# A change to a kernel

A Trainium2 kernel in Tile for eight cores. Each change is traced through the code before it is run; then its result is given, and at the end why.

## The inputs

From the reference program:

~~~python
kernel_name = 'mk_prb_d1_jaxref_r8_3fcf5b'
~~~

The reference program's inputs, by name, type and shape, before any split over the cores:

~~~text
L0_attn_x: bfloat16 [2, 512, 512]
L0_attn_Wq: bfloat16 [4096, 512]
L0_attn_Wk: bfloat16 [1024, 512]
L0_attn_Wv: bfloat16 [1024, 512]
L0_attn_Wo: bfloat16 [512, 4096]
L0_ffn_router_w: bfloat16 [512, 16]
L0_ffn_router_b: bfloat16 [16]
L0_ffn_router_bias: bfloat16 [16]
L0_ffn_ew1: bfloat16 [16, 512, 128]
L0_ffn_eb1: bfloat16 [16, 128]
L0_ffn_ew2: bfloat16 [16, 512, 128]
L0_ffn_eb2: bfloat16 [16, 128]
L0_ffn_ew3: bfloat16 [16, 128, 512]
L0_ffn_eb3: bfloat16 [16, 512]
L0_ffn_sw1: bfloat16 [512, 256]
L0_ffn_sb1: bfloat16 [256]
L0_ffn_sw2: bfloat16 [512, 256]
L0_ffn_sb2: bfloat16 [256]
L0_ffn_sw3: bfloat16 [256, 512]
L0_ffn_sb3: bfloat16 [512]
~~~

## The kernel

This version passes the check below.

~~~python
import numpy as np
import ml_dtypes
import concourse.bass as bass
import concourse.tile as tile
from concourse import mybir
FP32 = mybir.dt.float32
BF16 = mybir.dt.bfloat16
ACT = mybir.ActivationFunctionType
ALU = mybir.AluOpType
AX = mybir.AxisListType
PSUM = bass.MemoryType.PSUM
G4 = ("core_b", "hbm")
def input_shard_spec():
    return {
        "L0_attn_x": ("core_a", None, None),
        "L0_attn_Wq": (G4, None),
        "L0_attn_Wk": (G4, None),
        "L0_attn_Wv": (G4, None),
        "L0_attn_Wo": (None, G4),
        "L0_ffn_ew1": (G4, None, None),
        "L0_ffn_eb1": (G4, None),
        "L0_ffn_ew2": (G4, None, None),
        "L0_ffn_eb2": (G4, None),
        "L0_ffn_ew3": (G4, None, None),
        "L0_ffn_eb3": (G4, None),
        "L0_ffn_sw1": (None, G4),
        "L0_ffn_sb1": (G4,),
        "L0_ffn_sw2": (None, G4),
        "L0_ffn_sb2": (G4,),
        "L0_ffn_sw3": (G4, None),
    }
def _rope_tables(T=512, D=128):
    inv = 1.0 / 500000.0 ** (np.arange(0, D, 2, dtype=np.float32) / D)
    wavelen = 2.0 * np.pi / inv
    low_wl, high_wl = 1024 / 1.0, 1024 / 4.0
    inv_scaled = np.where(wavelen > low_wl, inv / 8.0, inv)
    smooth = (1024 / wavelen - 1.0) / (4.0 - 1.0)
    smoothed = (1.0 - smooth) / 8.0 * inv + smooth * inv
    med = (wavelen <= low_wl) & (wavelen >= high_wl)
    f = np.where(med, smoothed, inv_scaled).astype(np.float32)
    ang = np.arange(T, dtype=np.float32)[None, :] * f[:, None]
    c, s = np.cos(ang), np.sin(ang)
    return np.concatenate([c, c], 0), np.concatenate([s, -s], 0)
def kernel(tc, ins, outs):
    nc = tc.nc
    out = outs[0]
    T, H = 512, 512
    i_ = {k.replace("L0_attn_", "").replace("L0_ffn_", ""): v for k, v in ins.items()}
    cos, sin = _rope_tables()
    const = np.concatenate([np.eye(128, dtype=np.float32), cos, sin], 1).astype(ml_dtypes.bfloat16)
    cdram = nc.inline_tensor(const, name="rope_and_identity")
    gdram = nc.dram_tensor("gate_rows", [16, 512], BF16)
    pid = nc.sync.partition_id()
    from contextlib import ExitStack
    with ExitStack() as ctx:
        P1 = ctx.enter_context(tc.tile_pool(name="sb1", bufs=1))
        W2 = ctx.enter_context(tc.tile_pool(name="work", bufs=3))
        PG = ctx.enter_context(tc.tile_pool(name="psg", bufs=3, space=PSUM))
        PS = ctx.enter_context(tc.tile_pool(name="pss", bufs=3, space=PSUM))
        PO = ctx.enter_context(tc.tile_pool(name="pso", bufs=2, space=PSUM))
        cst = P1.tile([128, 128 + 2 * 512], BF16, name="cst")
        x_sb = P1.tile([128, 4, H], BF16, name="x_sb")
        ew1 = P1.tile([128, 4, 4, 128], BF16, name="ew1")
        ew2 = P1.tile([128, 4, 4, 128], BF16, name="ew2")
        ew3 = P1.tile([128, 4, H], BF16, name="ew3")
        sw12 = P1.tile([128, 4, 128], BF16, name="sw12")
        sw3x = P1.tile([128, H], BF16, name="sw3x")
        rw = P1.tile([128, 4, 16], BF16, name="rw")
        rb = P1.tile([128, 2, 16], BF16, name="rb")
        bia = P1.tile([128, 128], BF16, name="bia")
        wkT = P1.tile([128, 4, 256], BF16, name="wkT")
        wvT = P1.tile([128, 4, 256], BF16, name="wvT")
        wqT = [P1.tile([128, 4, 512], BF16, name=f"wqT{k}") for k in range(2)]
        woT = P1.tile([128, 8, H], BF16, name="woT")
        ident = cst[:, 0:128]
        cosT = cst[:, 128:640]
        sinT = cst[:, 640:1152]
        xr = i_["x"][0].rearrange("(n p) h -> p n h", p=128)
        nc.scalar.dma_start(out=x_sb[:, 2:4, :], in_=xr[:, 2:4, :])
        nc.scalar.dma_start(out=cst[:, 0:128], in_=cdram[:, 0:128])
        nc.sync.dma_start(out=x_sb[:, 0, :], in_=xr[:, 0, :])
        nc.sync.dma_start(out=x_sb[:, 1, :], in_=xr[:, 1, :])
        nc.sync.dma_start_transpose(out=wvT[:], in_=i_["Wv"][:, :])
        nc.sync.dma_start(out=rw[:], in_=i_["router_w"].rearrange("(n p) e -> p n e", p=128))
        nc.sync.dma_start_transpose(out=wkT[:], in_=i_["Wk"][:, :])
        nc.sync.dma_start(out=cst[:, 128:], in_=cdram[:, 128:])
        nc.sync.dma_start_transpose(out=wqT[0][:], in_=i_["Wq"][0:512, :])
        nc.sync.dma_start_transpose(out=wqT[1][:], in_=i_["Wq"][512:1024, :])
        nc.gpsimd.dma_start(out=rb[:, 0, :], in_=i_["router_b"].rearrange("(o e) -> o e", o=1).to_broadcast([128, 16]))
        nc.gpsimd.dma_start(out=rb[:, 1, :], in_=i_["router_bias"].rearrange("(o e) -> o e", o=1).to_broadcast([128, 16]))
        nc.gpsimd.memset(bia[:], 0.0)
        nc.gpsimd.dma_start(out=bia[0:4, :], in_=i_["eb1"][:, :])
        nc.gpsimd.dma_start(out=bia[4:8, :], in_=i_["eb2"][:, :])
        nc.gpsimd.dma_start(out=bia[8:9, 0:64], in_=i_["sb1"].rearrange("(o e) -> o e", o=1))
        nc.gpsimd.dma_start(out=bia[8:9, 64:128], in_=i_["sb2"].rearrange("(o e) -> o e", o=1))
        nc.gpsimd.memset(sw3x[64:128, :], 0.0)
        nc.sync.dma_start(out=sw12[:, :, 0:64], in_=i_["sw1"].rearrange("(n p) e -> p n e", p=128))
        nc.sync.dma_start(out=sw12[:, :, 64:128], in_=i_["sw2"].rearrange("(n p) e -> p n e", p=128))
        nc.sync.dma_start(out=ew1[:], in_=i_["ew1"].rearrange("e (n p) i -> p e n i", p=128))
        nc.sync.dma_start(out=ew2[:], in_=i_["ew2"].rearrange("e (n p) i -> p e n i", p=128))
        nc.sync.dma_start(out=ew3[:], in_=i_["ew3"].rearrange("e p h -> p e h"))
        nc.sync.dma_start_transpose(out=woT[:], in_=i_["Wo"][:, :])
        nc.sync.dma_start(out=sw3x[0:64, :], in_=i_["sw3"][:, :])
        nc.sync.dma_start(out=sw3x[64:68, :], in_=i_["eb3"][:, :])
        nc.sync.dma_start(out=sw3x[68:69, :], in_=i_["sb3"].rearrange("(o e) -> o e", o=1))
        V = nc.vector
        stats = P1.tile([128, 4, 6], FP32, name="stats")
        mv = P1.tile([128, 4, 2], FP32, name="mv")
        rstd = P1.tile([128, 4], FP32, name="rstd")
        xn = P1.tile([128, 4, H], BF16, name="xn")
        xnT = P1.tile([128, 4, T], BF16, name="xnT")
        eps = P1.tile([128, 1], FP32, name="eps")
        warm = P1.tile([128, 1], FP32, name="warm")
        kT = P1.tile([128, 2, T], BF16, name="kT")
        qT = P1.tile([128, 8, T], BF16, name="qT")
        vv = P1.tile([128, 4, 2, 129], BF16, name="vv")
        shx = P1.tile([128, T], BF16, name="shx")
        gx = P1.tile([16, T], BF16, name="gx")
        gb = P1.tile([128, 4, T], BF16, name="gb")
        gate = P1.tile([128, 4, 16], BF16, name="gate")
        bT = P1.tile([128, 16], FP32, name="bT")
        bTh = P1.tile([128, 16], FP32, name="bTh")
        OT = P1.tile([128, 8, T], BF16, name="OT")
        gT = P1.tile([128, 4, T], BF16, name="gT")
        rl = P1.tile([128, 8, 2, 2, 1], FP32, name="rl")
        nc.vector.memset(eps[:], 1e-5)
        nc.scalar.activation(warm[:], eps[:], ACT.Sqrt)
        nc.gpsimd.memset(vv[:, :, :, 128:129], 1.0)
        nc.gpsimd.memset(shx[64:128, :], 0.125)
        fill0 = nc.gpsimd.to_reg(0.0)
        fillm = nc.gpsimd.to_reg(-3.0e38)
        onef = P1.tile([128, 1], FP32, name="onef")
        V.memset(onef[:], 1.0)
        scale = 1.0 / np.sqrt(128.0)
        OFF = [0, 512, 1024, 896]
        PT = {}
        def evac(o, i, eng):
            if eng == "v":
                nc.vector.tensor_copy(o, i)
            else:
                nc.scalar.copy(o, i)
        def tblocks(dst, srcs, eng):
            ps = PG.tile([128, len(srcs), 128], BF16, tag="g", name="psT")
            for j, s in enumerate(srcs):
                nc.tensor.transpose(ps[:, j, :], s, ident)
            evac(dst, ps[:], eng)
        def layernorm():
            with tc.high_priority():
                for i in range(4):
                    V.bn_stats(stats[:, i, :], x_sb[:, i, :])
                    V.bn_aggr(mv[:, i, :], stats[:, i, :])
                    nc.scalar.activation(rstd[:, i:i + 1], mv[:, i, 1:2], ACT.Sqrt, bias=eps[:])
                    V.reciprocal(rstd[:, i:i + 1], rstd[:, i:i + 1])
                    V.tensor_scalar(xn[:, i, :], x_sb[:, i, :], mv[:, i, 0:1], rstd[:, i:i + 1], ALU.subtract, ALU.mult)
                nc.scalar.activation(warm[:], rstd[:, 3:4], ACT.Exp, scale=0.0)
        def x_trans(tb, eng):
            with tc.high_priority():
                tblocks(xnT[:, :, tb * 128:(tb + 1) * 128], [xn[:, tb, n * 128:(n + 1) * 128] for n in range(4)], eng)
        def proj_rope(dst, wT, c0):
            ps = PG.tile([128, T], FP32, tag="g", name="ps_qk")
            for hb in range(4):
                nc.tensor.matmul(ps[:], wT[:, hb, c0:c0 + 128], xnT[:, hb, :], start=hb == 0, stop=hb == 3)
            raw = W2.tile([128, T], BF16, name="raw")
            m1 = W2.tile([128, T], BF16, name="m1")
            m2 = W2.tile([128, T], BF16, name="m2")
            nc.scalar.copy(raw[:], ps[:])
            nc.gpsimd.tensor_tensor(m1[:], raw[:], cosT, ALU.mult)
            V.tensor_tensor(m2[0:64, :], raw[64:128, :], sinT[64:128, :], ALU.mult)
            V.tensor_tensor(m2[64:128, :], raw[0:64, :], sinT[0:64, :], ALU.mult)
            V.tensor_tensor(dst, m1[:], m2[:], ALU.add)
        def Kp(kv):
            proj_rope(kT[:, kv, :], wkT, kv * 128)
        def Qp(h):
            proj_rope(qT[:, h, :], wqT[h // 4], (h % 4) * 128)
        def Vp(tb, eng):
            ps = PG.tile([128, 2, 128], FP32, tag="g", name="ps_v")
            for hb in range(4):
                nc.tensor.matmul(ps[:], xnT[:, hb, tb * 128:(tb + 1) * 128], wvT[:, hb, :], start=hb == 0, stop=hb == 3)
            evac(vv[:, tb, :, 0:128], ps[:], eng)
        def router_mm(psr, tb):
            for hb in range(4):
                nc.tensor.matmul(psr[:, tb, :], xnT[:, hb, tb * 128:(tb + 1) * 128], rw[:, hb, :], start=hb == 0, stop=hb == 3)
        def router_vec(psr):
            R = lambda nm, *s: P1.tile([128, *s], FP32, name=nm)
            lg, sc, ky, m16a, m16b = R("lg", 4, 16), R("sc", 4, 16), R("ky", 4, 16), R("m16a", 4, 16), R("m16b", 4, 16)
            mx, sm, gm, gm2, gk = R("mx", 4, 1), R("sm", 4, 1), R("gm", 4, 4), R("gm2", 4, 4), R("gk", 4, 4)
            mx2 = R("mx2", 4, 1)
            tie = P1.tile([128, 16], FP32, name="tie")
            nc.gpsimd.iota(tie[:], pattern=[[1, 16]], base=0, channel_multiplier=0, allow_small_or_imprecise_dtypes=True)
            b16 = lambda a: a.to_broadcast([128, 4, 16])
            fe = lambda a: a.rearrange("p t (g e) -> p (t g) e", g=4)
            V.tensor_tensor(lg[:], psr[:], rb[:, 0:1, :].to_broadcast([128, 4, 16]), ALU.add)
            V.tensor_reduce(mx[:, :, 0], lg[:], AX.X, ALU.max)
            V.tensor_tensor(lg[:], lg[:], b16(mx[:]), ALU.subtract)
            nc.scalar.activation(sc[:], lg[:], ACT.Exp)
            V.tensor_reduce(sm[:, :, 0], sc[:], AX.X, ALU.add)
            V.reciprocal(sm[:], sm[:])
            V.tensor_tensor(sc[:], sc[:], b16(sm[:]), ALU.mult)
            V.tensor_tensor(sc[:], sc[:], rb[:, 1:2, :].to_broadcast([128, 4, 16]), ALU.add)
            V.scalar_tensor_tensor(ky[:], tie[:].rearrange("p (o e) -> p o e", o=1).to_broadcast([128, 4, 16]), -(2.0 ** -20), sc[:], ALU.mult, ALU.add)
            V.tensor_reduce(gm[:].rearrange("p t g -> p (t g)"), fe(ky[:]), AX.X, ALU.max)
            V.tensor_reduce(mx[:, :, 0], gm[:], AX.X, ALU.max)
            V.tensor_tensor(gk[:], gm[:], mx[:].to_broadcast([128, 4, 4]), ALU.is_equal)
            V.tensor_tensor(m16b[:], ky[:], b16(mx[:]), ALU.is_equal)
            V.scalar_tensor_tensor(gm2[:], gk[:], -1e30, gm[:], ALU.mult, ALU.add)
            V.tensor_reduce(mx2[:, :, 0], gm2[:], AX.X, ALU.max)
            V.scalar_tensor_tensor(m16b[:], m16b[:], -1e30, ky[:], ALU.mult, ALU.add)
            V.tensor_tensor(gk[:], gm[:], mx2[:].to_broadcast([128, 4, 4]), ALU.is_lt)
            V.scalar_tensor_tensor(fe(m16b[:]), gk[:].rearrange("p t (g o) -> p (t g) o", o=1).to_broadcast([128, 16, 4]), -1e30, fe(m16b[:]), ALU.mult, ALU.add)
            V.tensor_reduce(mx2[:, :, 0], m16b[:], AX.X, ALU.max)
            V.tensor_tensor(m16a[:], ky[:], b16(mx2[:]), ALU.is_ge)
            V.tensor_tensor(fe(m16a[:]), fe(m16a[:]), gk[:].rearrange("p t (g o) -> p (t g) o", o=1).to_broadcast([128, 16, 4]), ALU.is_gt)
            V.scalar_tensor_tensor(gate[:], m16a[:], 0.5, sc[:], ALU.mult, ALU.mult)
        def gate_trans():
            psg = PG.tile([16, 4, 128], BF16, tag="g", name="psgT")
            for tb in range(4):
                nc.tensor.transpose(psg[:, tb, :], gate[:, tb, :], ident)
            V.tensor_copy(gx[:], psg[:].rearrange("p a b -> p (a b)"))
            nc.sync.dma_start(out=gdram[:, :], in_=gx[:])
            own = gdram[bass.ds((pid % 4) * 4, 4), :]
            nc.sync.dma_start(out=gb[:], in_=own.rearrange("(o e) t -> o e t", o=1).to_broadcast([128, 4, 512]))
            nc.sync.dma_start(out=shx[64:68, :], in_=own)
        def bias_trans():
            psb = PG.tile([128, 128], BF16, tag="g", name="psbT")
            nc.tensor.transpose(psb[:], bia[:], ident)
            V.tensor_copy(bT[:], psb[:, 0:16])
            V.tensor_scalar(bTh[:], bT[:], 0.5, None, ALU.mult)
        def S(h):
            kv = h // 4
            pt = W2.tile([128, 1280], BF16, tag="pt", name="pt", bufs=3)
            PT[h] = pt
            for blk in ((0,), (1, 3), (2,)):
                ps = PS.tile([128, 512], FP32, tag="s", name="ps_s")
                o = 0
                for sb in blk:
                    n = 512 - sb * 128
                    nc.tensor.matmul(ps[:, o:o + n], kT[:, kv, sb * 128:(sb + 1) * 128], qT[:, h, sb * 128:512], start=True, stop=True)
                    o += n
                nc.scalar.activation(pt[:, OFF[blk[0]]:OFF[blk[0]] + o], ps[:, 0:o], ACT.Exp, scale=float(scale))
                for sb in blk:
                    o = OFF[sb]
                    nc.gpsimd.affine_select(pt[:, o:o + 128], pt[:, o:o + 128], pattern=[[1, 128]], compare_op=ALU.is_ge, fill=fill0, base=0, channel_multiplier=-1)
        ON = {}
        def PV(h):
            on = W2.tile([128, 4, 128], BF16, tag="on", name="on")
            ON[h] = on
            for j, tbs in enumerate(((0, 1), (2, 3))):
                po = PO.tile([128, 2, 129], FP32, tag="o", name="po")
                for k, tb in enumerate(tbs):
                    for sb in range(tb + 1):
                        o = OFF[sb] + (tb - sb) * 128
                        nc.tensor.matmul(po[:, k, :], PT[h][:, o:o + 128], vv[:, sb, h // 4, :], start=sb == 0, stop=sb == tb)
                V.reciprocal(rl[:, h, j], po[:, :, 128:129])
                V.tensor_tensor(on[:, 2 * j:2 * j + 2], po[:, :, 0:128], rl[:, h, j].to_broadcast([128, 2, 128]), ALU.mult)
        def OTt(h, eng="a"):
            tblocks(OT[:, h, :].rearrange("p (a b) -> p a b", a=4), [ON[h][:, tb, :] for tb in range(4)], eng)
        def softmax_ok_count():
            ok = P1.tile([128, 32], FP32, name="ok")
            cnt = P1.tile([128, 1], FP32, name="cnt")
            nok = P1.tile([1, 1], mybir.dt.int32, name="nok")
            r = rl[:].rearrange("p a b c d -> p (a b c d)")
            V.tensor_scalar(ok[:], r, 1e-30, None, ALU.is_gt)
            V.scalar_tensor_tensor(ok[:], r, 1e28, ok[:], ALU.is_lt, ALU.mult)
            V.tensor_reduce(cnt[:], ok[:], AX.X, ALU.add)
            def finish():
                pc = PG.tile([1, 1], FP32, tag="g", name="pc")
                nc.tensor.matmul(pc[:], cnt[:], onef[:], start=True, stop=True)
                V.tensor_copy(nok[:], pc[:])
                return nok
            return finish
        def attention_true_max():
            sc = P1.tile([128, 512], FP32, name="f_sc")
            pb = P1.tile([128, 512], BF16, name="f_p")
            pT = P1.tile([128, 4, 128], BF16, name="f_pT")
            nm = P1.tile([128, 1], FP32, name="f_nm")
            ll = P1.tile([128, 1], FP32, name="f_l")
            for kv in range(2):
                with tc.For_i(kv * 4, kv * 4 + 4, 1) as h:
                    for tb in range(4):
                        n = (tb + 1) * 128
                        ts = slice(tb * 128, n)
                        ps = PG.tile([128, 512], FP32, tag="g", name="f_ps")
                        nc.tensor.matmul(ps[:, 0:n], qT[:, bass.ds(h, 1), ts].rearrange("p o t -> p (o t)"), kT[:, kv, 0:n], start=True, stop=True)
                        nc.scalar.mul(sc[:, 0:n], ps[:, 0:n], float(scale))
                        nc.gpsimd.affine_select(sc[:, ts], sc[:, ts], pattern=[[-1, 128]], compare_op=ALU.is_ge, fill=fillm, base=0, channel_multiplier=1)
                        V.tensor_reduce(nm[:], sc[:, 0:n], AX.X, ALU.max)
                        V.tensor_scalar(nm[:], nm[:], -1.0, None, ALU.mult)
                        nc.scalar.activation(pb[:, 0:n], sc[:, 0:n], ACT.Exp, bias=nm[:], accum_out=ll[:])
                        V.reciprocal(ll[:], ll[:])
                        V.tensor_scalar(pb[:, 0:n], pb[:, 0:n], ll[:], None, ALU.mult)
                        pt = PG.tile([128, 4, 128], BF16, tag="g", name="f_pt")
                        for sb in range(tb + 1):
                            nc.tensor.transpose(pt[:, sb, :], pb[:, sb * 128:(sb + 1) * 128], ident)
                        nc.scalar.copy(pT[:, 0:tb + 1, :], pt[:, 0:tb + 1, :])
                        po = PG.tile([128, 128], FP32, tag="g", name="f_po")
                        for sb in range(tb + 1):
                            nc.tensor.matmul(po[:], vv[:, sb, kv, 0:128], pT[:, sb, :], start=sb == 0, stop=sb == tb)
                        V.tensor_copy(OT[:, bass.ds(h, 1), ts].rearrange("p o t -> p (o t)"), po[:])
        MV = {}
        def moe1(e):
            p1 = PG.tile([128, T], FP32, tag="g", name="p1")
            for hb in range(4):
                nc.tensor.matmul(p1[:], ew1[:, e, hb, :], xnT[:, hb, :], start=hb == 0, stop=hb == 3)
            th = W2.tile([128, T], BF16, name="th")
            u = W2.tile([128, T], BF16, name="u")
            v = W2.tile([128, T], BF16, name="v")
            MV[e] = v
            nc.scalar.activation(th[:], p1[:], ACT.Tanh, bias=bTh[:, e:e + 1], scale=0.5)
            V.scalar_tensor_tensor(v[:], p1[:], bT[:, e:e + 1], gb[:, e, :], ALU.add, ALU.mult)
            V.scalar_tensor_tensor(u[:], th[:], 1.0, v[:], ALU.add, ALU.mult)
            MV[e] = u
        def moe2(e):
            p2 = PG.tile([128, T], FP32, tag="g", name="p2")
            for hb in range(4):
                nc.tensor.matmul(p2[:], ew2[:, e, hb, :], xnT[:, hb, :], start=hb == 0, stop=hb == 3)
            V.scalar_tensor_tensor(gT[:, e, :], p2[:], bT[:, 4 + e:5 + e], MV[e][:], ALU.add, ALU.mult)
        def shared():
            psh = PG.tile([128, T], FP32, tag="g", name="psh")
            for hb in range(4):
                nc.tensor.matmul(psh[:], sw12[:, hb, :], xnT[:, hb, :], start=hb == 0, stop=hb == 3)
            th = W2.tile([64, T], BF16, name="ths")
            u = W2.tile([64, T], BF16, name="us")
            hs2 = W2.tile([64, T], BF16, name="hs2")
            nc.scalar.activation(th[:], psh[0:64, :], ACT.Tanh, bias=bTh[0:64, 8:9], scale=0.5)
            nc.scalar.activation(hs2[:], psh[64:128, :], ACT.Identity, bias=bTh[64:128, 8:9], scale=0.5)
            V.scalar_tensor_tensor(u[:], th[:], 1.0, hs2[:], ALU.add, ALU.mult)
            V.scalar_tensor_tensor(shx[0:64, :], psh[0:64, :], bT[0:64, 8:9], u[:], ALU.add, ALU.mult)
        grp = [list(range(8))]
        def acc_ffn(tb, c0, c1, pool, tag):
            ts = slice(tb * 128, (tb + 1) * 128)
            acc = pool.tile([128, c1 - c0], FP32, tag=tag, name="acc")
            nc.tensor.matmul(acc[:], shx[:, ts], sw3x[:, c0:c1], start=True, stop=False)
            for e in range(4):
                nc.tensor.matmul(acc[:], gT[:, e, ts], ew3[:, e, c0:c1], start=False, stop=False)
            return acc
        CH = [(0, 0, 512), (1, 0, 512), (2, 0, 512), (3, 0, 256), (3, 256, 512)]
        rc, ev, pa = [], [], []
        for k, (tb, c0, c1) in enumerate(CH):
            w = (c1 - c0) // 8
            pa.append(P1.tile([128, 8, w], BF16, name=f"part{k}"))
            rc.append(P1.tile([128, 8, w], BF16, name=f"rcv{k}"))
            ev.append(P1.tile([128, 2, 8, w], BF16, name=f"every{k}"))
        wz = P1.tile([128, 512], BF16, name="wz")
        V.memset(wz[:], 0.0)
        pw = PS.tile([128, 512], FP32, tag="s", name="pw")
        layernorm()
        with tc.manual_schedule(engines={mybir.EngineType.PE, mybir.EngineType.Pool}):
            for k in range(9):
                nc.tensor.matmul(pw[:], wz[:, 0:128], wz[:], start=True, stop=True)
            psr = PO.tile([128, 4, 16], FP32, tag="o", name="ps_r")
            x_trans(0, "a")
            x_trans(1, "a")
            router_mm(psr, 0)
            Vp(0, "a")
            x_trans(2, "a")
            router_mm(psr, 1)
            Vp(1, "a")
            x_trans(3, "v")
            router_mm(psr, 2)
            Vp(2, "a")
            Kp(0)
            Qp(0)
            router_mm(psr, 3)
            Vp(3, "a")
            Qp(1)
            bias_trans()
            Kp(1)
            Qp(2)
            S(0)
            router_vec(psr)
            shared()
            S(1)
            Qp(3)
            PV(0)
            for h in range(2, 8):
                S(h)
                if h + 2 < 8:
                    Qp(h + 2)
                PV(h - 1)
                if h == 2:
                    gate_trans()
                if h == 4:
                    nc.gpsimd.memset(rc[0][:, 0, 0:1], 0.0)
                    nc.gpsimd.tensor_scalar(sw3x[64:128, :], sw3x[64:128, :], 2.0, None, ALU.mult)
                if h >= 3:
                    (moe1 if h % 2 == 1 else moe2)((h - 3) // 2)
                OTt(h - 2)
            moe2(2)
            PV(7)
            moe1(3)
            OTt(6)
            moe2(3)
            OTt(7)
            count = softmax_ok_count()
            accs = [acc_ffn(0, 0, 512, PS, "s"), acc_ffn(1, 0, 512, PS, "s")]
            nok = count()
            accs += [acc_ffn(2, 0, 512, PS, "s"), acc_ffn(3, 0, 256, PO, "o"), acc_ffn(3, 256, 512, PO, "o")]
            nv = nc.values_load(nok[0:1, 0:1], min_val=0, max_val=4096)
            with tc.If(nv < 4096):
                attention_true_max()
        with tc.manual_schedule(engines={mybir.EngineType.PE, mybir.EngineType.Pool, mybir.EngineType.DVE}), tc.collective(replica_groups=grp, shared_outs=[r[:] for r in rc] + [r[:] for r in ev], sems=2 * len(CH)) as cc:
            for k, (tb, c0, c1) in enumerate(CH):
                part, rcv, every = pa[k], rc[k], ev[k]
                w = (c1 - c0) // 8
                ts = slice(tb * 128, (tb + 1) * 128)
                acc = accs[k]
                for h in range(8):
                    nc.tensor.matmul(acc[:], OT[:, h, ts], woT[:, h, c0:c1], start=False, stop=h == 7)
                V.scalar_tensor_tensor(part[:].rearrange("p a b -> p (a b)"), x_sb[:, tb, c0:c1], 0.25, acc[:], ALU.mult, ALU.add)
                cc.remote_dma_broadcast_einops(rcv[:], part[:], remote_sem=cc.sems[2 * k], rearrange="R p S f -> S p R f")
                cc.wait_inc(cc.sems[2 * k], 16, acquire=[rcv[:]])
                t1 = P1.tile([128, 2, 2, w], FP32, name=f"t1_{k}")
                fin = P1.tile([128, 2, w], BF16, name=f"fin{k}")
                r4 = rcv[:].rearrange("p (b r) f -> p b r f", b=2)
                V.tensor_tensor(t1[:], r4[:, :, 0:2, :], r4[:, :, 2:4, :], ALU.add)
                V.tensor_tensor(fin[:], t1[:, :, 0, :], t1[:, :, 1, :], ALU.add)
                cc.remote_dma_broadcast_einops(every[:], fin[:], remote_sem=cc.sems[2 * k + 1], repeat="R p b f -> S p b R f")
                cc.wait_inc(cc.sems[2 * k + 1], 16, acquire=[every[:]])
                nc.sync.dma_start(
                    out=out[:, ts, c0:c1].rearrange("b p f -> p b f"),
                    in_=every[:].rearrange("p b r f -> p b (r f)"))
~~~

## The check

Each version is built for the chip and then run in the instruction-level simulator with its race detector on. The run must end, and the outputs must be finite and agree with the reference within bounds. A version can fail by a data race, a semaphore race, a deadlock, NaN or inf, wrong values, a read of memory that it has not written, or a refusal by the build. The simulator fills memory that was never written with NaN and refuses most reads of bytes that still belong to an earlier tile. Tile gives a tile its slot at its first write; tiles of one tag take their slots in the order in which the code first writes them, while other ready work may be reordered; a deadlock over slots is found when the kernel is built.

## Change 1, to the kernel above

~~~diff
--- before.py
+++ after.py
@@ -81,11 +81,11 @@
         nc.sync.dma_start(out=x_sb[:, 0, :], in_=xr[:, 0, :])
         nc.sync.dma_start(out=x_sb[:, 1, :], in_=xr[:, 1, :])
         nc.sync.dma_start_transpose(out=wvT[:], in_=i_["Wv"][:, :])
-        nc.sync.dma_start(out=rw[:], in_=i_["router_w"].rearrange("(n p) e -> p n e", p=128))
         nc.sync.dma_start_transpose(out=wkT[:], in_=i_["Wk"][:, :])
         nc.sync.dma_start(out=cst[:, 128:], in_=cdram[:, 128:])
         nc.sync.dma_start_transpose(out=wqT[0][:], in_=i_["Wq"][0:512, :])
         nc.sync.dma_start_transpose(out=wqT[1][:], in_=i_["Wq"][512:1024, :])
+        nc.gpsimd.dma_start(out=rw[:], in_=i_["router_w"].rearrange("(n p) e -> p n e", p=128))
         nc.gpsimd.dma_start(out=rb[:, 0, :], in_=i_["router_b"].rearrange("(o e) -> o e", o=1).to_broadcast([128, 16]))
         nc.gpsimd.dma_start(out=rb[:, 1, :], in_=i_["router_bias"].rearrange("(o e) -> o e", o=1).to_broadcast([128, 16]))
         nc.gpsimd.memset(bia[:], 0.0)
@@ -144,19 +144,16 @@
             for j, s in enumerate(srcs):
                 nc.tensor.transpose(ps[:, j, :], s, ident)
             evac(dst, ps[:], eng)
-        def layernorm():
-            with tc.high_priority():
-                for i in range(4):
-                    V.bn_stats(stats[:, i, :], x_sb[:, i, :])
-                    V.bn_aggr(mv[:, i, :], stats[:, i, :])
-                    nc.scalar.activation(rstd[:, i:i + 1], mv[:, i, 1:2], ACT.Sqrt, bias=eps[:])
-                    V.reciprocal(rstd[:, i:i + 1], rstd[:, i:i + 1])
-                    V.tensor_scalar(xn[:, i, :], x_sb[:, i, :], mv[:, i, 0:1], rstd[:, i:i + 1], ALU.subtract, ALU.mult)
-                nc.scalar.activation(warm[:], rstd[:, 3:4], ACT.Exp, scale=0.0)
+        def ln_stats(i):
+            V.bn_stats(stats[:, i, :], x_sb[:, i, :])
+            V.bn_aggr(mv[:, i, :], stats[:, i, :])
+            nc.scalar.activation(rstd[:, i:i + 1], mv[:, i, 1:2], ACT.Sqrt, bias=eps[:])
+        def ln_norm(i):
+            V.reciprocal(rstd[:, i:i + 1], rstd[:, i:i + 1])
+            V.tensor_scalar(xn[:, i, :], x_sb[:, i, :], mv[:, i, 0:1], rstd[:, i:i + 1], ALU.subtract, ALU.mult)
         def x_trans(tb, eng):
-            with tc.high_priority():
-                tblocks(xnT[:, :, tb * 128:(tb + 1) * 128], [xn[:, tb, n * 128:(n + 1) * 128] for n in range(4)], eng)
-        def proj_rope(dst, wT, c0):
+            tblocks(xnT[:, :, tb * 128:(tb + 1) * 128], [xn[:, tb, n * 128:(n + 1) * 128] for n in range(4)], eng)
+        def proj_rope(dst, wT, c0, m1eng=nc.gpsimd):
             ps = PG.tile([128, T], FP32, tag="g", name="ps_qk")
             for hb in range(4):
                 nc.tensor.matmul(ps[:], wT[:, hb, c0:c0 + 128], xnT[:, hb, :], start=hb == 0, stop=hb == 3)
@@ -164,14 +161,14 @@
             m1 = W2.tile([128, T], BF16, name="m1")
             m2 = W2.tile([128, T], BF16, name="m2")
             nc.scalar.copy(raw[:], ps[:])
-            nc.gpsimd.tensor_tensor(m1[:], raw[:], cosT, ALU.mult)
+            m1eng.tensor_tensor(m1[:], raw[:], cosT, ALU.mult)
             V.tensor_tensor(m2[0:64, :], raw[64:128, :], sinT[64:128, :], ALU.mult)
             V.tensor_tensor(m2[64:128, :], raw[0:64, :], sinT[0:64, :], ALU.mult)
             V.tensor_tensor(dst, m1[:], m2[:], ALU.add)
-        def Kp(kv):
-            proj_rope(kT[:, kv, :], wkT, kv * 128)
-        def Qp(h):
-            proj_rope(qT[:, h, :], wqT[h // 4], (h % 4) * 128)
+        def Kp(kv, eng=nc.gpsimd):
+            proj_rope(kT[:, kv, :], wkT, kv * 128, eng)
+        def Qp(h, eng=nc.gpsimd):
+            proj_rope(qT[:, h, :], wqT[h // 4], (h % 4) * 128, eng)
         def Vp(tb, eng):
             ps = PG.tile([128, 2, 128], FP32, tag="g", name="ps_v")
             for hb in range(4):
@@ -180,37 +177,56 @@
         def router_mm(psr, tb):
             for hb in range(4):
                 nc.tensor.matmul(psr[:, tb, :], xnT[:, hb, tb * 128:(tb + 1) * 128], rw[:, hb, :], start=hb == 0, stop=hb == 3)
-        def router_vec(psr):
-            R = lambda nm, *s: P1.tile([128, *s], FP32, name=nm)
-            lg, sc, ky, m16a, m16b = R("lg", 4, 16), R("sc", 4, 16), R("ky", 4, 16), R("m16a", 4, 16), R("m16b", 4, 16)
-            mx, sm, gm, gm2, gk = R("mx", 4, 1), R("sm", 4, 1), R("gm", 4, 4), R("gm2", 4, 4), R("gk", 4, 4)
-            mx2 = R("mx2", 4, 1)
-            tie = P1.tile([128, 16], FP32, name="tie")
-            nc.gpsimd.iota(tie[:], pattern=[[1, 16]], base=0, channel_multiplier=0, allow_small_or_imprecise_dtypes=True)
-            b16 = lambda a: a.to_broadcast([128, 4, 16])
-            fe = lambda a: a.rearrange("p t (g e) -> p (t g) e", g=4)
+        R = lambda nm, *s: P1.tile([128, *s], FP32, name=nm)
+        lg, sc, ky, kz, km, t8 = R("lg", 4, 16), R("sc", 4, 16), R("ky", 4, 16), R("kz", 4, 16), R("km", 4, 16), R("t8", 4, 16)
+        rb2 = R("rb2", 1, 16)
+        gm, gn, gk, t4 = R("gm", 4, 4), R("gn", 4, 4), R("gk", 4, 4), R("t4", 4, 4)
+        mx, mx2, sm = R("mx", 4, 1), R("mx2", 4, 1), R("sm", 4, 1)
+        tie = P1.tile([128, 16], FP32, name="tie")
+        G = nc.gpsimd
+        G.iota(tie[:], pattern=[[1, 16]], base=0, channel_multiplier=0, allow_small_or_imprecise_dtypes=True)
+        b16 = lambda a: a.to_broadcast([128, 4, 16])
+        def tree16(dst, src, op):
+            G.tensor_tensor(t8[:, :, 0:8], src[:, :, 0:8], src[:, :, 8:16], op)
+            G.tensor_tensor(t8[:, :, 8:12], t8[:, :, 0:4], t8[:, :, 4:8], op)
+            G.tensor_tensor(t8[:, :, 12:14], t8[:, :, 8:10], t8[:, :, 10:12], op)
+            G.tensor_tensor(dst[:], t8[:, :, 12:13], t8[:, :, 13:14], op)
+        def tree4(dst, src, op):
+            G.tensor_tensor(t4[:, :, 0:2], src[:, :, 0:2], src[:, :, 2:4], op)
+            G.tensor_tensor(dst[:], t4[:, :, 0:1], t4[:, :, 1:2], op)
+        def router_logits(psr):
             V.tensor_tensor(lg[:], psr[:], rb[:, 0:1, :].to_broadcast([128, 4, 16]), ALU.add)
-            V.tensor_reduce(mx[:, :, 0], lg[:], AX.X, ALU.max)
-            V.tensor_tensor(lg[:], lg[:], b16(mx[:]), ALU.subtract)
+        def router_softmax():
+            tree16(mx, lg, ALU.max)
+            G.tensor_tensor(lg[:], lg[:], b16(mx[:]), ALU.subtract)
             nc.scalar.activation(sc[:], lg[:], ACT.Exp)
-            V.tensor_reduce(sm[:, :, 0], sc[:], AX.X, ALU.add)
+        def router_gate():
+            tree16(sm, sc, ALU.add)
             V.reciprocal(sm[:], sm[:])
-            V.tensor_tensor(sc[:], sc[:], b16(sm[:]), ALU.mult)
-            V.tensor_tensor(sc[:], sc[:], rb[:, 1:2, :].to_broadcast([128, 4, 16]), ALU.add)
-            V.scalar_tensor_tensor(ky[:], tie[:].rearrange("p (o e) -> p o e", o=1).to_broadcast([128, 4, 16]), -(2.0 ** -20), sc[:], ALU.mult, ALU.add)
-            V.tensor_reduce(gm[:].rearrange("p t g -> p (t g)"), fe(ky[:]), AX.X, ALU.max)
-            V.tensor_reduce(mx[:, :, 0], gm[:], AX.X, ALU.max)
-            V.tensor_tensor(gk[:], gm[:], mx[:].to_broadcast([128, 4, 4]), ALU.is_equal)
-            V.tensor_tensor(m16b[:], ky[:], b16(mx[:]), ALU.is_equal)
-            V.scalar_tensor_tensor(gm2[:], gk[:], -1e30, gm[:], ALU.mult, ALU.add)
-            V.tensor_reduce(mx2[:, :, 0], gm2[:], AX.X, ALU.max)
-            V.scalar_tensor_tensor(m16b[:], m16b[:], -1e30, ky[:], ALU.mult, ALU.add)
-            V.tensor_tensor(gk[:], gm[:], mx2[:].to_broadcast([128, 4, 4]), ALU.is_lt)
-            V.scalar_tensor_tensor(fe(m16b[:]), gk[:].rearrange("p t (g o) -> p (t g) o", o=1).to_broadcast([128, 16, 4]), -1e30, fe(m16b[:]), ALU.mult, ALU.add)
-            V.tensor_reduce(mx2[:, :, 0], m16b[:], AX.X, ALU.max)
-            V.tensor_tensor(m16a[:], ky[:], b16(mx2[:]), ALU.is_ge)
-            V.tensor_tensor(fe(m16a[:]), fe(m16a[:]), gk[:].rearrange("p t (g o) -> p (t g) o", o=1).to_broadcast([128, 16, 4]), ALU.is_gt)
-            V.scalar_tensor_tensor(gate[:], m16a[:], 0.5, sc[:], ALU.mult, ALU.mult)
+            G.tensor_tensor(sc[:], sc[:], b16(sm[:]), ALU.mult)
+            G.tensor_tensor(sc[:], sc[:], rb[:, 1:2, :].to_broadcast([128, 4, 16]), ALU.add)
+            G.tensor_scalar(tie[:], tie[:], -(2.0 ** -20), None, ALU.mult)
+            G.tensor_tensor(ky[:], sc[:], tie[:].rearrange("p (o e) -> p o e", o=1).to_broadcast([128, 4, 16]), ALU.add)
+            k4 = ky[:].rearrange("p t (g e) -> p (t g) e", g=4)
+            z4 = kz[:].rearrange("p t (g e) -> p (t g) e", g=4)
+            gmf = gm[:].rearrange("p t (g o) -> p (t g) o", o=1)
+            G.tensor_tensor(z4[:, :, 0:2], k4[:, :, 0:2], k4[:, :, 2:4], ALU.max)
+            G.tensor_tensor(gmf, z4[:, :, 0:1], z4[:, :, 1:2], ALU.max)
+            tree4(mx, gm, ALU.max)
+            G.tensor_tensor(gk[:], gm[:], mx[:].to_broadcast([128, 4, 4]), ALU.is_equal)
+            G.tensor_scalar(gk[:], gk[:], -1e30, None, ALU.mult)
+            G.tensor_tensor(gn[:], gm[:], gk[:], ALU.add)
+            tree4(mx2, gn, ALU.max)
+            G.tensor_tensor(gk[:], gm[:], mx2[:].to_broadcast([128, 4, 4]), ALU.is_lt)
+            G.tensor_scalar(gk[:], gk[:], -1e30, None, ALU.mult)
+            G.tensor_tensor(km[:].rearrange("p t (g e) -> p (t g) e", g=4), k4, gk[:].rearrange("p t (g o) -> p (t g) o", o=1).to_broadcast([128, 16, 4]), ALU.add)
+            G.tensor_tensor(kz[:], ky[:], b16(mx[:]), ALU.is_equal)
+            G.tensor_scalar(kz[:], kz[:], -1e30, None, ALU.mult)
+            G.tensor_tensor(kz[:], kz[:], km[:], ALU.add)
+            tree16(mx2, kz, ALU.max)
+            G.tensor_tensor(kz[:], km[:], b16(mx2[:]), ALU.is_ge)
+            G.tensor_scalar(kz[:], kz[:], 0.5, None, ALU.mult)
+            G.tensor_tensor(gate[:], kz[:], sc[:], ALU.mult)
         def gate_trans():
             psg = PG.tile([16, 4, 128], BF16, tag="g", name="psgT")
             for tb in range(4):
@@ -343,31 +359,43 @@
         wz = P1.tile([128, 512], BF16, name="wz")
         V.memset(wz[:], 0.0)
         pw = PS.tile([128, 512], FP32, tag="s", name="pw")
-        layernorm()
-        with tc.manual_schedule(engines={mybir.EngineType.PE, mybir.EngineType.Pool}):
-            for k in range(9):
+        ET = mybir.EngineType
+        with tc.manual_schedule(engines={ET.PE, ET.Pool, ET.DVE, ET.Activation}):
+            for k in range(12):
                 nc.tensor.matmul(pw[:], wz[:, 0:128], wz[:], start=True, stop=True)
             psr = PO.tile([128, 4, 16], FP32, tag="o", name="ps_r")
+            ln_stats(0)
+            ln_stats(1)
+            ln_norm(0)
             x_trans(0, "a")
+            ln_stats(2)
+            ln_norm(1)
             x_trans(1, "a")
+            ln_stats(3)
+            ln_norm(2)
+            x_trans(2, "a")
+            nc.scalar.activation(warm[:], rstd[:, 3:4], ACT.Exp, scale=0.0)
+            ln_norm(3)
             router_mm(psr, 0)
-            Vp(0, "a")
-            x_trans(2, "a")
+            Vp(0, "v")
+            x_trans(3, "v")
             router_mm(psr, 1)
-            Vp(1, "a")
-            x_trans(3, "v")
             router_mm(psr, 2)
+            Vp(1, "v")
+            router_mm(psr, 3)
+            router_logits(psr)
+            router_softmax()
+            Kp(0, V)
+            Qp(0, V)
+            router_gate()
             Vp(2, "a")
-            Kp(0)
-            Qp(0)
-            router_mm(psr, 3)
             Vp(3, "a")
-            Qp(1)
+            Qp(1, V)
             bias_trans()
-            Kp(1)
+            Kp(1, V)
+        with tc.manual_schedule(engines={ET.PE, ET.Pool}):
             Qp(2)
             S(0)
-            router_vec(psr)
             shared()
             S(1)
             Qp(3)
~~~

### Trace

1. Hunks in order.
 a. The `rw` load moves from the SP queue to the Pool queue; same tile and source view.
 b. `layernorm()` is split into `ln_stats(i)` and `ln_norm(i)`, and `high_priority` is dropped from it and from `x_trans`.
 c. `proj_rope`, `Kp` and `Qp` take an engine for the `m1` product, `nc.gpsimd` by default.
 d. `router_vec` becomes `router_logits` (VectorE), `router_softmax` and `router_gate` (mostly GpSimd). New P1 tiles are `kz`, `km`, `t8`, `rb2`, `gn`, `t4`; `m16a`, `m16b`, `gm2` go.
 e. The first part of the schedule becomes a manual block over PE, Pool, DVE and Activation, with 12 warm matmuls and a new order. The rest is in a second block over PE and Pool.

2. The `rw` load. It is a plain bf16 copy with no cast and no transpose, which either queue may issue. Its only readers are the `router_mm` matmuls through `rw[:, hb, :]`, and Tile makes them wait for the DMA. The remaining SP transposes stay on one queue, so no second transposing stream appears. Closed.

3. Layernorm, by trips. `ln_stats(0)` writes `stats[:,0]`, `mv[:,0]`, and ACT writes `rstd[:,0:1]`. `ln_norm(0)` takes the reciprocal and writes `xn[:,0]`. Then `x_trans(0)` reads four blocks of `xn[:,0]`. At i=2, `ln_stats(2)` comes before `ln_norm(1)`, and `ln_norm(2)` before `x_trans(2)`. At i=3, `ln_stats(3)`, the `warm` Exp, `ln_norm(3)`, and later `x_trans(3,"v")`.
 Does the `warm` activation read `rstd[:,3:4]` too early? ACT's Sqrt in `ln_stats(3)` wrote it before. The value is the standard deviation rather than its inverse, but `scale=0.0` makes the result 1, and `warm` has no later reader. The later reciprocal in place is ordered by the tracked dependency. Every `rstd` column is written once by ACT and once by DVE. Closed.

4. Can the four fixed orders form a cycle? All four follow one program order, so each data dependency inside the block points back in that order. Slots are what could point forward.
 PG has three slots of tag "g". `x_trans(0)`, `x_trans(1)`, `x_trans(2)` take them; `Vp(0)` is the fourth and needs the evacuation of `x_trans(0)`, an ACT copy placed before `ln_stats(2)`. `x_trans(3)` needs the evacuation of `x_trans(1)`. `Vp(1)` needs that of `x_trans(2)`. `Kp(0)` needs the DVE evacuation of `Vp(0)`, `Qp(0)` that of `x_trans(3)`, `Vp(2)` that of `Vp(1)`. Each of these precedes in the code.
 `psr` holds one of two "o" slots until the DVE read in `router_logits`; the first `po` comes in `PV(0)`, much later. `pw` is one "s" tile, written only by warm matmuls. `raw`, `m1`, `m2` have three buffers and their readers precede the fourth use. No cycle.

5. Are `xnT` blocks present before the matmuls that read them? `router_mm(0)` and `Vp(0)` need block 0. `router_mm(1)` and `Vp(1)` need block 1. `router_mm(2)` needs block 2; `router_mm(3)` needs block 3, from `x_trans(3,"v")`. `Kp(0)` and `Qp(0)` read all four and come after. Closed.

6. PSUM in `psr`. Four groups of 16 columns share one bank. Each group's `start` clears bits of the bank, but each runs hb 0..3 to its end before the next begins. The Trainium skill (PSUM) states that clearing takes bits and leaves data, so finished columns stay. `router_logits` reads all 64 columns after the fourth group; no PE write to that tile follows. No collision.

7. The DVE `m1`. `raw[:]` and `cosT` are both SBUF bf16 from partition 0, so the two inputs share a start quadrant. The `m2` halves pair 64 with 64 and 0 with 0. Legal. `m1` is complete before the add, by Tile's wait.

8. GpSimd operands. Pool reads `lg`, `sc`, `ky`, `kz`, `km`, `t8`, `t4`, `gm`, `gn`, `gk`, `mx`, `mx2`, `sm`, `tie`, `rb`: all SBUF. The only PSUM read of the router, `psr`, stays on `V`. Each op is an elementwise one on partitions 0..127, so each Q7 core reads only partitions that it wrote; the stale-read warning concerns partitions of a different core. Is `is_equal`, `is_lt`, `is_ge` or `max` illegal there? The Trainium skill does not list comparison ops by engine; nothing printed shows a refusal, and this stays a residual risk.

9. The tree by hand, 16 wide. `t8[0:8]` is the pairwise result, `t8[8:12]` folds 0:4 with 4:8, `t8[12:14]` folds 8:10 with 10:12, and `dst` folds 12 with 13. All 16 inputs enter once, sources and destinations are disjoint, and no unwritten column (14, 15) is read. `dst[:]` is [128,4,1], matching. `tree4`: `t4[0:2]` and then one result; columns 2, 3 are unread. `z4[:, :, 0:2]` is written before `z4[:, :, 0:1]` and `z4[:, :, 1:2]` are read.

10. Selection logic. `ky` is score plus `tie` times -2^-20; `tie` is scaled in place once, after `iota`. `gm` holds group maxima, `mx` the overall one. `gk` marks the top group, `gn` pushes it to -1e30, `mx2` is the second group maximum. Then `gk` marks groups below it, and `km` carries -1e30 there. `kz` removes the top element from `km`: `mx` still holds the maximum, since only `mx2` was rewritten. The second `mx2` is the runner-up inside the two groups, and `km >= mx2` keeps exactly two entries, as masked groups sit near -1e30.
 The old code got the same set through `ky >= mx2` gated by `gk`. The gate is 0.5 times mask times `sc`, `sc` including the bias as before. A 0 times -1e30 gives -0, harmless. Summation order in the softmax changes only by fp32 rounding; a near tie flipping is remote.

11. Is `sm` safe across engines? Pool writes it, `V.reciprocal(sm[:], sm[:])` rewrites it, and Pool reads it; DVE reaches it after the `Kp(0)` and `Qp(0)` ops, whose producers do not depend on `router_gate`. ACT's Exp of `lg` precedes the `raw` copies in ACT order and waits only on earlier Pool ops.

12. Names and space. `rb2` is allocated and never touched: no read, no slot need. The new kernel-level names `R`, `G`, `sc`, `mx`, `sm` collide with no later use; `attention_true_max` has its own `sc`. Growth is some hundred bytes per partition.

13. Second block. `gate`, `bTh`, `kT`, `qT[:,0:2]` come from the first block and have tracked readers: `gate_trans`, `shared`, `S(0)`. `S(1)` reads `qT[:,1]`, written by `Qp(1, V)`. `router_vec` is removed with its only call. Closed.

14. Forecast. No certain fault turned up. The riskiest new access is the Pool router chain, in particular the in-place reuse of `kz` and `mx2`; it closes with `G.tensor_tensor(kz[:], km[:], b16(mx2[:]), ALU.is_ge)` reading values all written earlier. Comparison ops on Pool (build refusal) and manual-schedule slot handling remain small doubts. A pass is expected.

Verdict before the run: it passes the check (chance of passing: 83 in 100).

### Result

The version was refused by the build.

~~~text
AssertionError: tensor_tensor on nc.gpsimd: max with in0 dt.float32, in1 dt.float32 and out dt.float32 has no Pool-engine datapath: with a floating-point out the Pool engine runs only pow, or add, subtract and mult on floating-point inputs (neuron-cc: NCC_IBIR766 "the Pool engine only supports pow/add/subtract/mult for float TensorTensor", or NCC_IXCG966 / NCC_IXCG083 when in0 is a 32- or 64-bit integer); use nc.vector.tensor_tensor
~~~

## Trying a fix

The message says that a `max` with float32 inputs and output has no Pool-engine datapath: with a floating-point output, Pool `tensor_tensor` runs only pow, or add, subtract and mult. The change sets `G = nc.gpsimd`; the first trace of `max` is `tree16(mx, lg, ALU.max)` in `router_softmax`, whose folds all use `G` on FP32 tiles. Step 8 left this very question open. The same slip sits in both lines of `tree4`, the two `z4` maxima, and the four comparisons `is_equal` (twice), `is_lt` and `is_ge`. The base kept these operations on `V`. The repair gives every maximum and comparison a VectorE instruction. The sum tree, subtract, adds and products are legal on Pool and stay there, so the router remains partly split out of VectorE.

~~~diff
--- before.py
+++ after.py
@@ -188,11 +188,12 @@
         b16 = lambda a: a.to_broadcast([128, 4, 16])
         def tree16(dst, src, op):
-            G.tensor_tensor(t8[:, :, 0:8], src[:, :, 0:8], src[:, :, 8:16], op)
-            G.tensor_tensor(t8[:, :, 8:12], t8[:, :, 0:4], t8[:, :, 4:8], op)
-            G.tensor_tensor(t8[:, :, 12:14], t8[:, :, 8:10], t8[:, :, 10:12], op)
-            G.tensor_tensor(dst[:], t8[:, :, 12:13], t8[:, :, 13:14], op)
+            E = V if op == ALU.max else G
+            E.tensor_tensor(t8[:, :, 0:8], src[:, :, 0:8], src[:, :, 8:16], op)
+            E.tensor_tensor(t8[:, :, 8:12], t8[:, :, 0:4], t8[:, :, 4:8], op)
+            E.tensor_tensor(t8[:, :, 12:14], t8[:, :, 8:10], t8[:, :, 10:12], op)
+            E.tensor_tensor(dst[:], t8[:, :, 12:13], t8[:, :, 13:14], op)
         def tree4(dst, src, op):
-            G.tensor_tensor(t4[:, :, 0:2], src[:, :, 0:2], src[:, :, 2:4], op)
-            G.tensor_tensor(dst[:], t4[:, :, 0:1], t4[:, :, 1:2], op)
+            V.tensor_tensor(t4[:, :, 0:2], src[:, :, 0:2], src[:, :, 2:4], op)
+            V.tensor_tensor(dst[:], t4[:, :, 0:1], t4[:, :, 1:2], op)
         def router_logits(psr):
             V.tensor_tensor(lg[:], psr[:], rb[:, 0:1, :].to_broadcast([128, 4, 16]), ALU.add)
@@ -211,19 +212,19 @@
             z4 = kz[:].rearrange("p t (g e) -> p (t g) e", g=4)
             gmf = gm[:].rearrange("p t (g o) -> p (t g) o", o=1)
-            G.tensor_tensor(z4[:, :, 0:2], k4[:, :, 0:2], k4[:, :, 2:4], ALU.max)
-            G.tensor_tensor(gmf, z4[:, :, 0:1], z4[:, :, 1:2], ALU.max)
+            V.tensor_tensor(z4[:, :, 0:2], k4[:, :, 0:2], k4[:, :, 2:4], ALU.max)
+            V.tensor_tensor(gmf, z4[:, :, 0:1], z4[:, :, 1:2], ALU.max)
             tree4(mx, gm, ALU.max)
-            G.tensor_tensor(gk[:], gm[:], mx[:].to_broadcast([128, 4, 4]), ALU.is_equal)
+            V.tensor_tensor(gk[:], gm[:], mx[:].to_broadcast([128, 4, 4]), ALU.is_equal)
             G.tensor_scalar(gk[:], gk[:], -1e30, None, ALU.mult)
             G.tensor_tensor(gn[:], gm[:], gk[:], ALU.add)
             tree4(mx2, gn, ALU.max)
-            G.tensor_tensor(gk[:], gm[:], mx2[:].to_broadcast([128, 4, 4]), ALU.is_lt)
+            V.tensor_tensor(gk[:], gm[:], mx2[:].to_broadcast([128, 4, 4]), ALU.is_lt)
             G.tensor_scalar(gk[:], gk[:], -1e30, None, ALU.mult)
             G.tensor_tensor(km[:].rearrange("p t (g e) -> p (t g) e", g=4), k4, gk[:].rearrange("p t (g o) -> p (t g) o", o=1).to_broadcast([128, 16, 4]), ALU.add)
-            G.tensor_tensor(kz[:], ky[:], b16(mx[:]), ALU.is_equal)
+            V.tensor_tensor(kz[:], ky[:], b16(mx[:]), ALU.is_equal)
             G.tensor_scalar(kz[:], kz[:], -1e30, None, ALU.mult)
             G.tensor_tensor(kz[:], kz[:], km[:], ALU.add)
             tree16(mx2, kz, ALU.max)
-            G.tensor_tensor(kz[:], km[:], b16(mx2[:]), ALU.is_ge)
+            V.tensor_tensor(kz[:], km[:], b16(mx2[:]), ALU.is_ge)
             G.tensor_scalar(kz[:], kz[:], 0.5, None, ALU.mult)
             G.tensor_tensor(gate[:], kz[:], sc[:], ALU.mult)
~~~

Every Pool `tensor_tensor` left in the router is an add, subtract or mult on floating-point inputs. The moved operations follow program order in the block that fixes Pool and DVE alike, and Tile's waits cover each handover, so no cycle forms. The values are unchanged. Remaining risks are a second build refusal that the first one hid, for instance over the unused `rb2`, or a slot deadlock in the manual order; both look small. Chance of passing: 84 in 100.

The patched version passed the check.

The run confirms that the build accepts the router with float maxima and comparisons on `V` and its sums, subtraction and products on Pool, and that outputs agree; the patched version was not run on a chip. The patch cures the fault. It gives up 18 Pool instructions, now issued on VectorE, while 17 instructions of the router's softmax and gate arithmetic stay on Pool. No run tested the moved lines one by one, and no printed place is left to mend.

## Why change 1 failed

The deciding rule comes from the message: on Pool, a `tensor_tensor` is accepted by its operation and dtypes, not only by where its operands lie. SBUF operands on partitions 0..127 therefore did not make these lines legal. Before the change the router took its maxima with `V.tensor_reduce` and its comparisons with `V.tensor_tensor`, and Pool's only `tensor_tensor` was the product for `m1`.

On a chip. The build refuses this version, so no program exists and nothing reaches a chip.

The trace in hindsight. Step 8 went wrong. It asked the right question, "Is `is_equal`, `is_lt`, `is_ge` or `max` illegal there?", and left it as a residual risk because "nothing printed shows a refusal". Legality was checked by memory and partition, not by operation and dtype. The code before the change gave a reason for suspicion: `ALU.is_ge` on Pool appeared there only as the `compare_op` of `affine_select`, a different instruction. The exact list of allowed operations stands only in the message.

The Trainium skill's GPSIMD page could mislead here, since it advises VectorE for "Elementwise add/mul/max" on grounds of speed; the message settles that a float max as a `tensor_tensor` has no Pool datapath. Step 8 was also wrong that comparison ops are not listed by engine: the table of the five engines in the architecture overview lists compare for VectorE and not for GpSimdE.

Step 9 followed the trees' columns without their engine. Step 14 named a build refusal as a small doubt, though it was certain on every schedule. The selection arithmetic of steps 9 and 10 held, as the patched version keeps it and passed.

To carry over. When elementwise work moves from VectorE to `nc.gpsimd`, check each `tensor_tensor` by op and by input and output dtype: with a floating-point output the build accepts on Pool only pow, or add, subtract and mult on floating-point inputs, so a max or a comparison that writes a floating-point output cannot move there as a `tensor_tensor`.
